# Decoder layer: self-attention, cross-attention and quantised feed-forward over eight batches

A Trainium2 kernel in raw Bass, and a series of changes to it. Each change is traced through the code, then its result is given.

The kernel runs eight batches through `over_batches`: batch 0 as "first", batches 1 to 6 in a `Fori` loop as "mid", batch 7 as "last", each with eight steps of one head pair. TensorE makes the projections, scores and transposes, ScalarE the exponentials and high parts, VectorE the maxima, low parts and norms, GpSimd the inverse roots and probability scaling, and SP issues most loads. Extra work such as the value quarters V0 and W1 to W3 goes through one PSUM tensor, `side_bank`, in the order of `TASKS`. Counting semaphores order the engines: `side_index` numbers each task's use of `side_bank`, TensorE waits for `side_free` at that number, and the first reader of that use waits for `side_full` at one more. A start-up section fills the pipeline before the first step.

## The inputs

The reference program's inputs, by name, type and shape:

~~~text
x: float32 [8, 256, 128]
ctx_1024: float32 [8, 512, 128]
L0_attn_norm_scale: float32 [128]
L0_attn_wq: float32 [128, 16, 64]
L0_attn_wk: float32 [128, 16, 64]
L0_attn_wv: float32 [128, 16, 64]
L0_attn_w_out: float32 [16, 64, 128]
L0_attn_b_out: float32 [128]
L0_xattn_Wk: float32 [128, 128]
L0_xattn_Wv: float32 [128, 128]
L0_xattn_bv: float32 [128]
L0_xattn_Wq: float32 [128, 128]
L0_xattn_bq: float32 [128]
L0_xattn_Wo: float32 [128, 128]
L0_xattn_bo: float32 [128]
L0_ffn_w1: float32 [512, 128]
L0_ffn_b1: float32 [512]
L0_ffn_w2: float32 [128, 512]
L0_ffn_b2: float32 [128]
~~~

## The kernel

This version passes the check below. Parts that the changes do not touch are left out, as marked.

~~~python
from contextlib import ExitStack
import concourse.bass as bass
from concourse import mybir
F32 = mybir.dt.float32
F32R = mybir.dt.float32r
F16 = mybir.dt.float16
ALU = mybir.AluOpType
ACT = mybir.ActivationFunctionType
X_AXIS = mybir.AxisListType.X
P = 128
LN_EPS = 1e-5
RMS_EPS = 1e-6
QUANT_EPS = 1e-8
ROUND = 1.5 * 2.0**23
HALF_BASE = 1024.0
ROUND_HALF = ROUND + 0x6400
PLACE = {(0, 0): "W2", (0, 1): "TC", (1, 0): "W1", (2, 0): "W3", (2, 1): "TX", (3, 0): "QX", (3, 1): "TH",
         (4, 0): "SX0", (4, 1): "PX0", (5, 0): "SX1", (5, 1): "PX1", (6, 0): "UX", (6, 1): "OX", (7, 0): "V0"}
PAIRS_PER_BATCH = 8
PREPARE = ["TH", "V0"]
OWN = ["W1", "W2", "W3"]
AFTER_LAST = ["UX", "OX"]
LAST_PLACE = {k: t for k, t in PLACE.items() if t not in [*PREPARE, *AFTER_LAST]}
LAST_PLACE[7, 0] = "TL"
LAST_PLACE |= {(PAIRS_PER_BATCH, n): t for n, t in enumerate(AFTER_LAST)}
PLACES = {"first": {k: t for k, t in PLACE.items() if t in [*PREPARE, *OWN]}, "mid": PLACE, "last": LAST_PLACE}
PLACES["first"].pop((0, 0))
PLACES["first"] |= {(3, 0): "XW", (5, 0): "XE"}
TASKS = {kind: [places[k] for k in sorted(places)] for kind, places in PLACES.items()}
TASKS["start"] = [*PREPARE, "V2"]
PAIRED = ["TC", "TH", "TX", "QX", "TL", "XW"]
def decoder_layer(nc, x, ctx_in, norm_scale, wq, wk, wv, w_out, b_out, xWk, xWv, xbv, xWq, xbq,
                  xWo, xbo, w1, b1, w2, b2, out):
    B, S, D = x.shape
    H, E = wq.shape[1], wq.shape[2]
    SC = ctx_in.shape[1]
    F = w1.shape[0]
    QT = S // P
    CT = SC // P
    FT = F // P
    PAIRS = H // 2
    NT = B * QT
    assert D == P and 2 * E == P and PAIRS == PAIRS_PER_BATCH and QT == 2 and CT == 4 and B == 8 and FT == 4
    ASCALE = float(E) ** -0.5
    XSCALE = float(D) ** -0.5
    CHUNKS = NT // 4
    LAST = B - 1
    def before(kind, b, counted):
        per = {k: sum(t in counted for t in tasks) for k, tasks in TASKS.items()}
        if kind == "start":
            return 0
        if kind == "first":
            return per["start"]
        if kind == "mid":
            return b * per["mid"] + (per["start"] + per["first"] - per["mid"])
        before_last = per["start"] + per["first"] + (LAST - 1) * per["mid"]
        return before_last if kind == "last" else before_last + per["last"]
    def side_before(kind, b):
        return before(kind, b, [*PREPARE, *LAST_PLACE.values(), "XW", "XE", "V2"])
    def side_index(kind, b, task):
        return side_before(kind, b) + TASKS[kind].index(task)
    def pair_index(kind, b, task):
        return before(kind, b, PAIRED) + [t for t in TASKS[kind] if t in PAIRED].index(task)
    def wait(eng, sem, value):
        if isinstance(value, int) and value <= 0:
            return
        eng.wait_ge(sem, value)
    with ExitStack() as ctx:
        def sb(name, shape, dt=F32):
            return ctx.enter_context(nc.sbuf_tensor(name, shape, dt))
        def bank(name):
            return ctx.enter_context(nc.psum_tensor(name, [P, 512], F32))
        def sem(name):
            return ctx.enter_context(nc.semaphore(name))
        ident = sb("ident", [P, P])
        ident16 = sb("ident16", [P, P], F16)
        ln_pow = sb("ln_pow", [P, QT])
        scale_d = sb("scale_d", [P, 1])
        big = sb("big", [P, FT * NT * P])
        wq_sb, wk_sb, wv_sb = (big[:, n * H * E:(n + 1) * H * E] for n in range(3))
        h_sb = big[:].rearrange("p (c t) -> p c t", c=FT)
        wqk_hi = sb("wqk_hi", [P, 2, PAIRS, P], F32R)
        wqk_lo = sb("wqk_lo", [P, 2, PAIRS, P], F32R)
        wv_hi = sb("wv_hi", [P, H * E], F32R)
        wv_lo = sb("wv_lo", [P, H * E], F32R)
        wo_sb = sb("wo_sb", [P, PAIRS, D])
        bout_row = sb("bout_row", [P, D])
# ... lines 88 to 280 left out
        def by_act(n, c):
            return c == FT - 1 or (c == FT - 2 and n % 2 == 1)
        def over_batches(eng, step):
            for j in range(PAIRS):
                step("first", 0, 0, -1, j)
            with eng.Fori(0, (B - 2) // 2) as i:
                for j in range(PAIRS):
                    step("mid", i * 2 + 1, 1, i, j)
                for j in range(PAIRS):
                    step("mid", i * 2 + 2, 0, i, j)
            for j in range(PAIRS):
                step("last", LAST, LAST % 2, (LAST - 1) // 2, j)
        def ahead(kind, j, pairs):
            return not (kind == "last" and j + pairs >= PAIRS)
        def side_at(kind, j, place):
            return PLACES[kind].get((j, place))
        block = ctx.enter_context(nc.Block())
        @block.sync
        def _(sp):
            def load_rows(b, parity):
                wait(sp, xn1_done, b - 1)
                wait(sp, xb_done, b - 1)
                sp.dma_start(x_sb[:, parity], x[bass.ds(b, 1)].rearrange("a (t p) d -> p (a t) d", p=P)
                             ).then_inc(load_x[parity], 16)
            def load_context(b, parity):
                wait(sp, ln_stats[2], b - 1)
                sp.dma_start(c_sb[:, parity], ctx_in[bass.ds(b, 1)].rearrange("a (t p) d -> p (a t) d", p=P)
                             ).then_inc(load_c[parity], 16)
            load_rows(0, 0)
            for half in range(2):
                cols = slice(half * 512, half * 512 + 512)
                sp.dma_start(wq_sb[:, cols], wq.rearrange("d h e -> d (h e)")[:, cols]).then_inc(load_wq[half], 16)
                sp.dma_start(wv_sb[:, cols], wv.rearrange("d h e -> d (h e)")[:, cols]).then_inc(load_wv[half], 16)
            load_rows(1, 1)
            sp.dma_start(wo_sb[:], w_out.rearrange("h e d -> (h e) d").rearrange("(j p) d -> p j d", p=P)
# ... lines 316 to 343 left out
        def _(pe):
            def three_passes(dst, lhs_hi, lhs_lo, rhs_hi, rhs_lo):
                nc.tensor.matmul(dst, lhs_hi, rhs_hi, start=True, stop=False)
                nc.tensor.matmul(dst, lhs_hi, rhs_lo, start=False, stop=False)
                return nc.tensor.matmul(dst, lhs_lo, rhs_hi, start=False, stop=True)
            def project_qk(pair, hp, bank):
                for n in range(2):
                    last = three_passes(bank[:, n * S:(n + 1) * S], wqk_hi[:, n, pair, :], wqk_lo[:, n, pair, :],
                                        ht_hi[:, hp], ht_lo[:, hp])
                last.then_inc(q_raw, 1)
            def scores(parity, banks=score_bank):
                for t in range(QT):
                    for n, (query, key) in enumerate(((q_hi, q_hi), (q_hi, q_lo), (q_lo, q_hi))):
                        for r in range(2):
                            rows = slice(r * E, (r + 1) * E)
                            last = nc.tensor.matmul(banks[r][:, t * S:(t + 1) * S],
                                                    query[rows, parity, 0, t * P:(t + 1) * P], key[rows, parity, 1, :],
                                                    start=(n == 0), stop=(n == 2))
                            if t == QT - 1 and n == 2:
                                last.then_inc(score_raw, 1)
            def turn_probs(slot):
# ... lines 365 to 368 left out
                last.then_inc(pT_raw, 1)
            def values(pair, slots, vp):
                for kt in range(QT):
                    for r in range(2):
                        h = 2 * pair + r
                        last = nc.tensor.matmul(o_bank[r * E:(r + 1) * E, 0:S], v_sb[:, vp, kt, h * E:(h + 1) * E],
                                                pT[:, slots[r], kt, :], start=(kt == 0), stop=(kt == QT - 1))
                last.then_inc(o_raw, 1)
            def project_out(pair):
# ... lines 378 to 381 left out
                if pair == PAIRS - 1:
                    last.then_inc(acc_raw, 1)
            def side(kind, b, p, i, task):
                wait(pe, side_free, side_index(kind, b, task))
                if task == "TH":
# ... lines 387 to 399 left out
                elif task[0] in "VW":
                    t, half = int(task[1]) // 2, int(task[1]) % 2
                    vp = p if task[0] == "V" else 1 - p
                    if kind in ("start", "first"):
                        pe.wait_ge(wv_done, half + 1)
                    rows, cols = slice(t * P, (t + 1) * P), slice(half * 512, half * 512 + 512)
                    last = three_passes(side_bank[:], ht_hi[:, vp, rows], ht_lo[:, vp, rows], wv_hi[:, cols], wv_lo[:, cols])
# ... lines 407 to 434 left out
            def step(kind, b, parity, i, j):
                g = b * PAIRS + j
                more_q, more_scores, cross = ahead(kind, j, 3), ahead(kind, j, 2), kind != "first"
                if kind == "first" and j == 1:
                    pe.wait_ge(wqk_lo_done, 4)
                if more_q:
                    project_qk((j + 3) % PAIRS, parity if j < PAIRS - 3 else 1 - parity, q_banks[(j + 3) % 2])
                if task := side_at(kind, j, 0):
                    side(kind, b, 1 - parity, i, task)
                if cross and j == 1:
                    pe.wait_ge(o_done, g - 1)
                    project_out(PAIRS - 1)
                if more_scores:
                    pe.wait_ge(q_lo_done, g + 3)
                    pe.wait_ge(exp_done, 2 if kind == "first" and j == 0 else 2 * g + 4)
                    scores(j % 2)
                pe.wait_ge(prob_done, 2 * g + 1)
                wait(pe, pT_done, 2 * g)
                turn_probs(2 * j % 8)
                if not (kind == "first" and j < 1):
                    wait(pe, o_done, g - 1)
                if j != 1 and not (kind == "first" and j < 2):
                    if j == 2:
                        wait(pe, x1_done, b)
                    if kind == "first" and j == 2:
                        pe.wait_ge(load_wo, 16)
                    project_out((j - 2) % PAIRS)
                if task := side_at(kind, j, 1):
                    side(kind, b, 1 - parity, i, task)
                if not (kind == "first" and j < 1):
                    if j == 1:
                        pe.wait_ge(side_free, side_index(kind, b, "W1"))
                    slot = 2 * (j - 1) % 4
                    values((j - 1) % PAIRS, (slot, slot + 1), 1 - parity if j == 0 else parity)
                pe.wait_ge(prob_done, 2 * g + 2)
                pe.wait_ge(pT_done, 2 * g + 1)
                turn_probs(2 * j % 8 + 1)
            def keep_warm(count, lhs, rhs, dst):
                for _ in range(count):
                    nc.tensor.matmul(dst, lhs, rhs, start=True, stop=True)
            pe.wait_ge(consts, 1)
            keep_warm(12, ident[:], ident[:], score_bank[0][:, 0:P])
            side("start", -1, 0, 0, "TH")
            pe.wait_ge(side_free, 1)
            pe.wait_ge(wqk_lo_done, 2)
            project_qk(0, 0, q_banks[0])
            project_qk(1, 0, q_banks[1])
            project_qk(2, 0, turned_bank)
            side("start", -1, 0, 0, "V0")
            pe.wait_ge(q_lo_done, 1)
            scores(0)
            pe.wait_ge(q_lo_done, 2)
            scores(1, (o_bank, acc_bank))
            side("start", -1, 0, 0, "V2")
            over_batches(pe, step)
            pe.wait_ge(pT_done, B * H)
            pe.wait_ge(o_done, B * PAIRS - 1)
            values(PAIRS - 1, (2, 3), LAST % 2)
            project_out(PAIRS - 2)
            pe.wait_ge(o_done, B * PAIRS)
            project_out(PAIRS - 1)
            for task in AFTER_LAST:
                side("last", LAST, 1 - LAST % 2, LAST // 2, task)
            def turn_rows(dst, first, count):
                for t in range(count):
                    last = nc.tensor.transpose(dst[:, t * P:(t + 1) * P], xn3_all[:, first + t, :], ident[:])
                last.then_inc(xr_raw, 1)
            pe.wait_ge(xn2_done, B)
            for t in range(QT):
                last = nc.tensor.transpose(acc_bank[:, t * P:(t + 1) * P], xn2[:, t, :], ident[:])
            last.then_inc(last_xT_raw, 1)
            pe.wait_ge(xn3_done, LAST - 1)
            turn_rows(score_bank[1], 0, 4)
            pe.wait_ge(last_xT_lo, 1)
            three_passes(o_bank[:, 0:S], c_hi[:], c_lo[:], x2T_hi[:], x2T_lo[:]).then_inc(last_qx_raw, 1)
# ... lines 510 to 512 left out
            for t in range(QT):
                if t == 1:
                    pe.wait_ge(xr_done, 1)
                rows = slice(t * P, (t + 1) * P)
                three_passes(score_bank[t][:], qx_hi[:, rows], qx_lo[:, rows], cT_hi[:], cT_lo[:]).then_inc(last_sx_raw, 1)
            pe.wait_ge(w_q_done, 2)
            for c in range(FT):
# ... lines 520 to 524 left out
            for t in range(QT):
                pe.wait_ge(last_exp_done, t + 1)
                for kt in range(CT):
                    last = nc.tensor.transpose(pT_bank[t][:, kt * P:(kt + 1) * P], x_prob[:, t, kt * P:(kt + 1) * P], ident[:])
                last.then_inc(last_px_raw, 1)
            pe.wait_ge(side_free, side_before("end", B))
# ... lines 531 to 540 left out
            def spread_max(n, dst):
                pe.wait_ge(fmax_done, n + 1)
                nc.tensor.matmul(dst, fmax[:, n:n + 1].to_broadcast([P, P]), ident[:], start=True, stop=True
                                 ).then_inc(gmax_raw, 1)
# ... lines 545 to 585 left out
        def _(act):
            def copy(dst, src, **kw):
                return nc.scalar.activation(dst, src, ACT.Copy, **kw)
            def split_hi(parity, bank):
                return copy(q_hi[:, parity].rearrange("p r q -> p (r q)"), bank[:]).then_inc(q_hi_done, 1)
            def exps(r, slot, banks=score_bank):
                for t in range(QT):
                    last = nc.scalar.activation(prob[:, slot, t, :], banks[r][:, t * S:(t + 1) * S], ACT.Exp,
                                                bias=negmax[:, slot, t:t + 1], scale=1.0,
                                                accum_out=rowsum[:, slot, t:t + 1])
                last.then_inc(exp_done, 1)
            def side(kind, b, p, task):
                if task in ("OX", "XE"):
                    return
                if task[:2] == "SX":
                    t = int(task[2])
                    act.wait_ge(x_max_done, b * 2 + (t - 1))
                    nc.scalar.activation(x_prob[:, t, :], side_bank[:], ACT.Exp, bias=x_negmax[:, t:t + 1], scale=1.0,
                                         accum_out=x_rowsum[:, t:t + 1]).then_inc(side_free, 1)
                    return
                act.wait_ge(side_full, side_index(kind, b, task) + 1)
                if task == "TH":
                    copy(ht_hi[:, p], side_bank[:, 0:S], scale=scale_d[:]).then_inc(side_hi, 1)
                elif task in ("TC", "TL"):
                    copy(cT_hi[:], side_bank[:]).then_inc(side_hi, 1)
                elif task == "XW":
                    copy(c_hi[:], side_bank[:, 0:D], scale=XSCALE).then_inc(side_hi, 1)
                elif task == "TX":
                    copy(x2T_hi[:], side_bank[:, 0:S]).then_inc(side_hi, 1)
                elif task == "QX":
                    nc.scalar.activation(qx_hi[:], side_bank[:, 0:S], ACT.Identity, bias=qx_bias[:]).then_inc(side_hi, 1)
                elif task[0] in "VW":
                    t, half = int(task[1]) // 2, int(task[1]) % 2
                    vp = p if task[0] == "V" else 1 - p
                    copy(v_sb[:, vp, t, half * 512:half * 512 + 512], side_bank[:]).then_inc(side_free, 1)
                elif task[:2] == "PX":
                    copy(x_pT[:, :, int(task[2]), :], side_bank[:].rearrange("p (k q) -> p k q", q=P)
                         ).then_inc(side_free, 1)
                else:
                    copy(uT[:], side_bank[:, 0:S]).then_inc(side_free, 1)
            def step(kind, b, parity, i, j):
# ... lines 627 to 631 left out
                if task := side_at(kind, j, 0):
                    side(kind, b, 1 - parity, task)
                if more_scores:
                    act.wait_ge(max_done, 2 * g + 5)
                    exps(0, (2 * j + 4) % 8)
                if task := side_at(kind, j, 1):
                    side(kind, b, 1 - parity, task)
                if more_scores:
                    act.wait_ge(max_done, 2 * g + 6)
                    exps(1, (2 * j + 5) % 8)
                if not (kind == "first" and j < 1):
                    act.wait_ge(o_raw, g)
                    copy(oT[:, (j - 1) % 2], o_bank[:, 0:S]).then_inc(o_done, 1)
                if kind == "last" and j == 1:
                    act.wait_ge(w_inv_done, 1)
                    for c in range(FT):
                        copy(w_t[:, c * D:(c + 1) * D], w1_sb[:, c, :], bias=ROUND, scale=w_inv[:, c:c + 1])
                    copy(w_t[:, F:2 * F], w2_sb[:], bias=ROUND, scale=w_inv[:, FT:FT + 1]).then_inc(w_t_done, 1)
            def load_keys(half):
                cols = slice(half * 512, half * 512 + 512)
                act.dma_start(wk_sb[:, cols], wk.rearrange("d h e -> d (h e)")[:, cols]).then_inc(load_wk[half], 16)
            load_keys(0)
            act.dma_start(scale_d[:], norm_scale.rearrange("(p a) -> p a", a=1)).then_inc(load_scale, 16)
            load_keys(1)
            def weights_hi(n, half):
                copy(wqk_hi[:, n, 4 * half:4 * half + 4, :],
                     (wq_sb, wk_sb)[n][:, half * 512:half * 512 + 512].rearrange("p (j d) -> p j d", d=P),
                     scale=(ASCALE, 1.0)[n]).then_inc(wqk_hi_done, 1)
            def values_hi(half):
                cols = slice(half * 512, half * 512 + 512)
                act.wait_ge(load_wv[half], 16)
                copy(wv_hi[:, cols], wv_sb[:, cols]).then_inc(wv_hi_done, 1)
            act.wait_ge(load_wk[0], 16)
            weights_hi(1, 0)
            act.wait_ge(load_wq[0], 16)
            weights_hi(0, 0)
            act.wait_ge(load_scale, 16)
            side("start", -1, 0, "TH")
            values_hi(0)
            act.wait_ge(q_raw, 1)
            split_hi(0, q_banks[0])
            act.wait_ge(q_raw, 2)
            split_hi(1, q_banks[1])
            act.wait_ge(load_wk[1], 16)
            weights_hi(1, 1)
            side("start", -1, 0, "V0")
            act.wait_ge(load_wq[1], 16)
            weights_hi(0, 1)
            act.wait_ge(q_raw, 3)
            act.wait_ge(score_raw, 2)
            split_hi(0, turned_bank)
            act.wait_ge(max_done, 1)
            exps(0, 0)
            act.wait_ge(max_done, 2)
            exps(1, 1)
            side("start", -1, 0, "V2")
            act.wait_ge(max_done, 3)
            exps(0, 2, (o_bank, acc_bank))
            act.wait_ge(max_done, 4)
            exps(1, 3, (o_bank, acc_bank))
            values_hi(1)
            over_batches(act, step)
            act.wait_ge(o_raw, B * PAIRS)
            copy(oT[:, (PAIRS - 1) % 2], o_bank[:, 0:S]).then_inc(o_done, 1)
            for task in AFTER_LAST:
                side("last", LAST, 1 - LAST % 2, task)
            def keep_rows(src, first, count, value):
                act.wait_ge(xr_raw, value)
                nc.scalar.activation(xrT[:, first * P:(first + count) * P], src[:, 0:count * P], ACT.Relu
                                     ).then_inc(xr_done, 1)
            act.wait_ge(last_xT_raw, 1)
            copy(x2T_hi[:], acc_bank[:, 0:S]).then_inc(last_xT_hi, 1)
            keep_rows(score_bank[1], 0, 4, 1)
            act.wait_ge(last_qx_raw, 1)
            nc.scalar.activation(qx_hi[:], o_bank[:, 0:S], ACT.Identity, bias=qx_bias[:]).then_inc(last_qx_hi, 1)
            keep_rows(pT_bank[0], 4, 4, 2)
            keep_rows(pT_bank[1], 8, 4, 3)
            for t in range(QT):
                act.wait_ge(x_max_done, 2 * LAST + t + 1)
                nc.scalar.activation(x_prob[:, t, :], score_bank[t][:], ACT.Exp, bias=x_negmax[:, t:t + 1], scale=1.0,
                                     accum_out=x_rowsum[:, t:t + 1]).then_inc(last_exp_done, 1)
            act.wait_ge(last_px_raw, 2)
            copy(x_pT[:, :, 1, :], pT_bank[1][:].rearrange("p (k q) -> p k q", q=P)).then_inc(last_px_odd, 1)
            for t, bank_u in enumerate((score_bank[0], side_bank)):
                act.wait_ge(last_ux_raw, t + 1)
                copy(uT[:, t * P:(t + 1) * P], bank_u[:, 0:P]).then_inc(last_ux_done, 1)
# ... lines 718 to 743 left out
        def _(dve):
            def subtract(dst, whole, hi):
                return nc.vector.tensor_tensor(dst, whole, hi.bitcast(F32), ALU.subtract)
            def split_lo(parity, bank):
                subtract(q_lo[:, parity].rearrange("p r q -> p (r q)"), bank[:],
                         q_hi[:, parity].rearrange("p r q -> p (r q)")).then_inc(q_lo_done, 1)
            def maxima(r, slot, banks=score_bank):
                nc.vector.tensor_reduce(negmax[:, slot], banks[r][:].rearrange("p (t k) -> p t k", k=S), X_AXIS,
                                        ALU.max, negate=True).then_inc(max_done, 1)
            def invert_sums(slot):
                nc.vector.reciprocal(rinv[:, slot], rowsum[:, slot]).then_inc(rinv_done, 1)
            def keep_turned(slot):
                nc.vector.tensor_copy(pT[:, slot].rearrange("p k q -> p (k q)"), turned_bank[:]).then_inc(pT_done, 1)
            def statistics(k, src, n):
                for t in range(QT):
                    last = nc.vector.bn_stats(stats[k][:, t, :], src[t])
                last.then_inc(ln_stats[k], 1)
                dve.wait_ge(ln_stats[k], n)
            def aggregate(k, n, mul, add):
                for t in range(QT):
                    last = nc.vector.bn_aggr(mv[k][:, t, :], stats[k][:, t, :])
                last.then_inc(ln_mv[k], 1)
                dve.wait_ge(ln_mv[k], n)
                nc.vector.tensor_scalar(veps[k][:], mv[k][:, :, 1], mul, add, ALU.mult, ALU.add).then_inc(ln_veps[k], 1)
            FIRST_NORM = (1.0 + RMS_EPS, RMS_EPS * LN_EPS)
            PLAIN_NORM = (1.0, LN_EPS)
            def normalise(k, dst, src, n, done):
                dve.wait_ge(ln_rstd[k], n)
                for t in range(QT):
                    last = nc.vector.tensor_scalar(dst[t], src[t], mv[k][:, t, 0:1], rstd[k][:, t:t + 1],
                                                   ALU.subtract, ALU.mult)
                last.then_inc(done, 1)
            def tiles(t3):
                return [t3[:, t, :] for t in range(QT)]
            def batch_tiles(rows, b):
                return [rows[:, bass.ds((b - 1) * QT + t, 1), :].rearrange("p a d -> p (a d)") for t in range(QT)]
            def x2_of(b):
                return batch_tiles(x2_all, b)
            def residual(b, p):
                wait(dve, x1b_done, b - 1)
                dve.wait_ge(acc_raw, b)
                dve.wait_ge(xb_done, b)
                nc.vector.tensor_tensor(x1_sb[:], acc_bank[:, 0:S].rearrange("p (t d) -> p t d", d=D), xb_sb[:, p],
                                        ALU.add).then_inc(x1_done, 1)
                dve.wait_ge(x1_done, b)
                statistics(1, tiles(x1_sb), b)
            def side(kind, b, p, task):
                n = side_index(kind, b, task)
                if task in PAIRED:
                    dve.wait_ge(side_hi, pair_index(kind, b, task) + 1)
                    if task == "TH":
                        last = nc.vector.scalar_tensor_tensor(out=ht_lo[:, p], in0=side_bank[:, 0:S], scalar=scale_d[:],
                                                              in1=ht_hi[:, p].bitcast(F32), op0=ALU.mult, op1=ALU.subtract)
                    elif task == "XW":
                        nc.vector.scalar_tensor_tensor(out=c_lo[:], in0=side_bank[:, 0:D], scalar=XSCALE,
                                                       in1=c_hi[:].bitcast(F32), op0=ALU.mult, op1=ALU.subtract
                                                       ).then_inc(xw_done, 1)
                        nc.vector.tensor_scalar(qx_bias[:], side_bank[:, D:D + 1], XSCALE, None, ALU.mult).then_inc(xw_done, 1)
                        last = nc.vector.tensor_copy(xwoT[:], side_bank[:, 2 * D:3 * D])
                    elif task in ("TC", "TL"):
                        last = subtract(cT_lo[:], side_bank[:], cT_hi[:])
                    elif task == "TX":
                        last = subtract(x2T_lo[:], side_bank[:, 0:S], x2T_hi[:])
                    else:
                        last = nc.vector.scalar_tensor_tensor(out=qx_lo[:], in0=side_bank[:, 0:S], scalar=qx_bias[:],
                                                              in1=qx_hi[:].bitcast(F32), op0=ALU.add, op1=ALU.subtract)
                    last.then_inc(side_free, 1)
                elif task == "XE":
                    dve.wait_ge(side_full, n + 1)
                    nc.vector.tensor_tensor(xout_row[:], side_bank[:, D:2 * D], xbo_row[:], ALU.add).then_inc(e_done, 1)
                    nc.vector.tensor_copy(e_sb[:], side_bank[:, 0:D]).then_inc(side_free, 1)
                elif task[:2] == "SX":
                    dve.wait_ge(side_full, n + 1)
                    t = int(task[2])
                    nc.vector.tensor_reduce(x_negmax[:, t:t + 1], side_bank[:], X_AXIS, ALU.max, negate=True
                                            ).then_inc(x_max_done, 1)
                elif task == "PX1":
                    dve.wait_ge(side_free, n)
                    nc.vector.reciprocal(x_rinv[:], x_rowsum[:]).then_inc(x_rinv_done, 1)
                elif task == "OX":
                    dve.wait_ge(side_full, n + 1)
                    dve.wait_ge(x_rinv_done, b)
                    dve.wait_ge(x1b_done, b)
                    x2 = x2_of(b)
                    for t in range(QT):
                        last = nc.vector.scalar_tensor_tensor(
                            out=x2[t], in0=side_bank[:, t * D:(t + 1) * D], scalar=x_rinv[:, t:t + 1],
                            in1=x1b_sb[:, t, :], op0=ALU.mult, op1=ALU.add)
                    last.then_inc(side_free, 1)
# ... lines 833 to 838 left out
            def weights(j):
# ... lines 840 to 849 left out
                elif j == 3:
                    dve.wait_ge(w_t_done, 1)
                    nc.vector.tensor_scalar(w1_q[:].rearrange("p c d -> p (c d)"), w_t[:, 0:F], ROUND, None, ALU.subtract
                                            ).then_inc(w_q_done, 1)
                    nc.vector.tensor_scalar(w2_q[:], w_t[:, F:2 * F].rearrange("p (f c) -> p c f", c=FT), ROUND, None,
                                            ALU.subtract).then_inc(w_q_done, 1)
            def step(kind, b, parity, i, j):
                g = b * PAIRS + j
                prepare, cross = kind != "last", kind != "first"
                more_scores = ahead(kind, j, 2)
                if ahead(kind, j, 1):
                    dve.wait_ge(exp_done, 2 * g + 4)
                    invert_sums((2 * j + 3) % 8)
                if kind == "mid" and j == PAIRS - 1:
                    aggregate(2, b, *PLAIN_NORM)
                if prepare and j == 0:
                    dve.wait_ge(load_x[1 - parity], (i + 2) * 16)
                    statistics(0, tiles(x_sb[:, 1 - parity]), b + 2)
                if cross and j == 2:
                    normalise(1, tiles(xn2), tiles(x1_sb), b, xn2_done)
                if prepare and j == 3:
                    normalise(0, tiles(xn1), tiles(x_sb[:, 1 - parity]), b + 2, xn1_done)
                if task := side_at(kind, j, 0):
                    side(kind, b, 1 - parity, task)
                if cross and j == 1:
                    residual(b, 1 - parity)
                if more_scores:
                    dve.wait_ge(score_raw, 2 * g + 5)
                    maxima(0, (2 * j + 4) % 8)
                dve.wait_ge(pT_raw, 2 * g + 1)
                keep_turned(2 * j % 4)
                if more_scores:
                    dve.wait_ge(score_raw, 2 * g + 6)
                    maxima(1, (2 * j + 5) % 8)
                if prepare and j == 0:
                    aggregate(0, b + 2, *FIRST_NORM)
                if cross and j == 1:
                    aggregate(1, b, *PLAIN_NORM)
                if ahead(kind, j, 3):
                    dve.wait_ge(q_hi_done, g + 4)
                    split_lo((j + 3) % 2, q_banks[(j + 3) % 2])
                if task := side_at(kind, j, 1):
                    side(kind, b, 1 - parity, task)
                if kind == "mid" and j == PAIRS - 2:
                    dve.wait_ge(side_free, side_index(kind, b, "OX") + 1)
                if more_scores:
                    dve.wait_ge(exp_done, 2 * g + 5)
                    invert_sums((2 * j + 4) % 8)
                dve.wait_ge(pT_raw, 2 * g + 2)
                keep_turned(2 * j % 4 + 1)
                if kind == "mid" and j == PAIRS - 2:
                    statistics(2, x2_of(b), b)
                if kind == "mid" and j == PAIRS - 1:
                    cross_norm(b)
                if kind == "last":
                    weights(j)
            dve.wait_ge(load_x[0], 16)
            statistics(0, tiles(x_sb[:, 0]), 1)
            aggregate(0, 1, *FIRST_NORM)
            def weights_lo(n, half, order):
                dve.wait_ge(wqk_hi_done, order)
                pairs = slice(4 * half, 4 * half + 4)
                nc.vector.scalar_tensor_tensor(
                    out=wqk_lo[:, n, pairs, :],
                    in0=(wq_sb, wk_sb)[n][:, half * 512:half * 512 + 512].rearrange("p (j d) -> p j d", d=P),
                    scalar=(ASCALE, 1.0)[n], in1=wqk_hi[:, n, pairs, :].bitcast(F32), op0=ALU.mult, op1=ALU.subtract
                ).then_inc(wqk_lo_done, 1)
            weights_lo(1, 0, 1)
            normalise(0, tiles(xn1), tiles(x_sb[:, 0]), 1, xn1_done)
            weights_lo(0, 0, 2)
            side("start", -1, 0, "TH")
            def values_lo(half):
                cols = slice(half * 512, half * 512 + 512)
                dve.wait_ge(wv_hi_done, half + 1)
                subtract(wv_lo[:, cols], wv_sb[:, cols], wv_hi[:, cols]).then_inc(wv_done, 1)
            values_lo(0)
            dve.wait_ge(q_hi_done, 1)
            split_lo(0, q_banks[0])
            dve.wait_ge(q_hi_done, 2)
            split_lo(1, q_banks[1])
            weights_lo(1, 1, 3)
            for h in range(2):
                dve.wait_ge(score_raw, h + 1)
                maxima(h, h)
            dve.wait_ge(q_hi_done, 3)
            split_lo(0, turned_bank)
            dve.wait_ge(score_raw, 3)
            maxima(0, 2, (o_bank, acc_bank))
            dve.wait_ge(exp_done, 1)
            invert_sums(0)
            dve.wait_ge(score_raw, 4)
            maxima(1, 3, (o_bank, acc_bank))
            dve.wait_ge(exp_done, 2)
            invert_sums(1)
            weights_lo(0, 1, 4)
            dve.wait_ge(exp_done, 3)
            invert_sums(2)
            values_lo(1)
            over_batches(dve, step)
            residual(B, LAST % 2)
            aggregate(1, B, *PLAIN_NORM)
            normalise(1, tiles(xn2), tiles(x1_sb), B, xn2_done)
            side("last", LAST, 1 - LAST % 2, "OX")
            dve.wait_ge(last_xT_hi, 1)
            subtract(x2T_lo[:], acc_bank[:, 0:S], x2T_hi[:]).then_inc(last_xT_lo, 1)
            dve.wait_ge(side_free, side_index("last", LAST, "OX") + 1)
            statistics(2, x2_of(LAST), LAST)
            aggregate(2, LAST, *PLAIN_NORM)
            dve.wait_ge(last_qx_hi, 1)
            nc.vector.scalar_tensor_tensor(out=qx_lo[:], in0=o_bank[:, 0:S], scalar=qx_bias[:], in1=qx_hi[:].bitcast(F32),
                                           op0=ALU.add, op1=ALU.subtract).then_inc(last_qx_lo, 1)
            cross_norm(LAST)
            for t in range(QT):
                dve.wait_ge(last_sx_raw, t + 1)
                nc.vector.tensor_reduce(x_negmax[:, t:t + 1], score_bank[t][:], X_AXIS, ALU.max, negate=True
                                        ).then_inc(x_max_done, 1)
            dve.wait_ge(last_px_raw, 1)
# ... lines 967 to 983 left out
            dve.wait_ge(last_x2_done, 2)
            statistics(2, x2_of(B), B)
            aggregate(2, B, *PLAIN_NORM)
            nc.vector.tensor_reduce(x2_top[:], x2_all[:, NT - QT:NT, :], X_AXIS, ALU.max).then_inc(x2_top_done, 1)
            dve.wait_ge(ln_rstd[2], B)
            dve.wait_ge(x2_top_done, 1)
            for t in range(QT):
                nc.vector.tensor_scalar(max3[:, LAST + t:LAST + t + 1], x2_top[:, t:t + 1], mv[2][:, t, 0:1],
                                        rstd[2][:, t:t + 1], ALU.subtract, ALU.mult).then_inc(max3_done, 1)
            def spread(n):
                dve.wait_ge(gmax_raw, n + 1)
# ... lines 995 to 1001 left out
                dve.wait_ge(s_inv_done, n + 1)
            def bias_columns(n, cols, done):
                nc.vector.tensor_scalar(b_t[:, cols], b_w[:, cols], s_inv[:, n:n + 1], ROUND, ALU.mult, ALU.add
                                        ).then_inc(b_t_done, 1)
                dve.wait_ge(b_t_done, n + 1)
                nc.vector.scalar_tensor_tensor(out=b_col[:, cols], in0=b_t[:, cols], scalar=ROUND, in1=w_off[:, cols],
                                               op0=ALU.subtract, op1=ALU.subtract).then_inc(done, 1)
            dve.wait_ge(max3_done, LAST + QT)
            nc.vector.tensor_reduce(fmax[:, 0:1], max3[:], X_AXIS, ALU.max).then_inc(fmax_done, 1)
# ... lines 1011 to 1013 left out
            def quantise_x(n):
                nc.vector.tensor_scalar(xrT[:, n * 512:(n + 1) * 512], xrT[:, n * 512:(n + 1) * 512], s_inv[:, 0:1],
                                        ROUND_HALF, ALU.mult, ALU.add).then_inc((xq_even, xq_odd)[n % 2], 1)
# ... lines 1017 to 1056 left out
        def _(pool):
            def inverse_root(k, n):
                pool.wait_ge(ln_veps[k], n)
                nc.gpsimd.tensor_tensor(rstd[k][:], veps[k][:], ln_pow[:], ALU.pow).then_inc(ln_rstd[k], 1)
            def add_bias(p):
                nc.gpsimd.tensor_tensor(xb_sb[:, p], x_sb[:, p], bout_row[:].unsqueeze(1).to_broadcast([P, QT, D]),
                                        ALU.add).then_inc(xb_done, 1)
            def scale_probs(slot):
                nc.gpsimd.tensor_tensor(prob[:, slot], prob[:, slot], rinv[:, slot].unsqueeze(2).to_broadcast([P, QT, S]),
                                        ALU.mult).then_inc(prob_done, 1)
            def cross_bias(b):
                pool.wait_ge(e_done, 1)
                pool.wait_ge(x1_done, b)
                wait(pool, ln_stats[2], b - 1)
                nc.gpsimd.tensor_tensor(x1b_sb[:], x1_sb[:], xout_row[:].unsqueeze(1).to_broadcast([P, QT, D]),
                                        ALU.add).then_inc(x1b_done, 1)
            def step(kind, b, parity, i, j):
                g = b * PAIRS + j
                prepare, cross = kind != "last", kind != "first"
                more_scores = ahead(kind, j, 2)
                if prepare and j == 0:
                    inverse_root(0, b + 2)
                if kind == "mid" and j == PAIRS - 1:
                    inverse_root(2, b)
                if cross and j == 1:
                    inverse_root(1, b)
                if more_scores:
                    pool.wait_ge(rinv_done, 2 * g + 5)
                    scale_probs((2 * j + 4) % 8)
                if prepare and j == 2:
                    wait(pool, x1_done, b)
                    add_bias(1 - parity)
                if cross and j == 3:
                    cross_bias(b)
                if more_scores:
                    pool.wait_ge(rinv_done, 2 * g + 6)
                    scale_probs((2 * j + 5) % 8)
            nc.gpsimd.memset(ident[:], 0.0).then_inc(consts_zero, 1)
            nc.gpsimd.memset(ln_pow[:], -0.5).then_inc(consts_zero, 1)
            pool.wait_ge(consts_zero, 2)
            nc.gpsimd.affine_select(out=ident[:], in_=ident[:], compare_op=ALU.not_equal, fill=1.0, base=0,
                                    pattern=[[-1, P]], channel_multiplier=1).then_inc(consts, 1)
            inverse_root(0, 1)
            pool.wait_ge(consts, 1)
            nc.gpsimd.tensor_copy(ident16[:], ident[:]).then_inc(consts, 1)
            for h in range(4):
                pool.wait_ge(rinv_done, h + 1)
                scale_probs(h)
            pool.wait_ge(load_cross, 16 * 8)
            nc.gpsimd.tensor_copy(xbv_wide[:], xbv_sb[:].to_broadcast([P, P])).then_inc(bv_wide_done, 1)
            pool.wait_ge(load_x[0], 16)
            add_bias(0)
            over_batches(pool, step)
            inverse_root(1, B)
            inverse_root(2, LAST)
            cross_bias(B)
            inverse_root(2, B)
_INS = ['x', 'ctx_1024', 'L0_attn_norm_scale', 'L0_attn_wq', 'L0_attn_wk', 'L0_attn_wv', 'L0_attn_w_out',
        'L0_attn_b_out', 'L0_xattn_Wk', 'L0_xattn_Wv', 'L0_xattn_bv', 'L0_xattn_Wq', 'L0_xattn_bq', 'L0_xattn_Wo',
        'L0_xattn_bo', 'L0_ffn_w1', 'L0_ffn_b1', 'L0_ffn_w2', 'L0_ffn_b2']
def kernel(**inputs):
# ... lines 1118 to 1123 left out
    for name in _INS:
        a = _np.ascontiguousarray(inputs[name])
        arrays[f"in_{name}_dram"] = a
        args.append(nc.dram_tensor(f"in_{name}_dram", a.shape, _mybir.dt.from_np(a.dtype), kind="ExternalInput").ap())
    out = nc.dram_tensor("out_0_dram", inputs["x"].shape, _mybir.dt.float32, kind="ExternalOutput").ap()
    decoder_layer(nc, *args, out)
    r = _run(nc, [arrays], core_ids=[0])
    return r.results[0]["out_0_dram"]
~~~

## The check

Each version is built for the chip and then run in the instruction-level simulator with its race detector on. The run must end, and the outputs must be finite and agree with the reference within bounds. A version can fail by a data race (a PSUM bank conflict among them), a semaphore race, a deadlock, NaN or inf, wrong values, a read of memory that it has not written, or a refusal by the build. The simulator fills memory that was never written with NaN and refuses most reads of bytes that still belong to an earlier tile.

## Change 1, to the kernel above

~~~diff
--- before.py
+++ after.py
@@ -56,7 +56,7 @@
         before_last = per["start"] + per["first"] + (LAST - 1) * per["mid"]
         return before_last if kind == "last" else before_last + per["last"]
     def side_before(kind, b):
-        return before(kind, b, [*PREPARE, *LAST_PLACE.values(), "XW", "XE", "V2"])
+        return before(kind, b, [*PREPARE, *LAST_PLACE.values(), "XW", "XE"])
     def side_index(kind, b, task):
         return side_before(kind, b) + TASKS[kind].index(task)
     def pair_index(kind, b, task):
@@ -473,19 +473,21 @@
                 for _ in range(count):
                     nc.tensor.matmul(dst, lhs, rhs, start=True, stop=True)
             pe.wait_ge(consts, 1)
-            keep_warm(12, ident[:], ident[:], score_bank[0][:, 0:P])
+            keep_warm(7, ident[:], ident[:], score_bank[0][:, 0:P])
+            pe.wait_ge(load_x[0], 16)
+            keep_warm(9, ident[:], ident[:], score_bank[0][:, 0:P])
             side("start", -1, 0, 0, "TH")
+            keep_warm(5, ident[:], ident[:], score_bank[0][:, 0:P])
             pe.wait_ge(side_free, 1)
             pe.wait_ge(wqk_lo_done, 2)
             project_qk(0, 0, q_banks[0])
             project_qk(1, 0, q_banks[1])
             project_qk(2, 0, turned_bank)
-            side("start", -1, 0, 0, "V0")
             pe.wait_ge(q_lo_done, 1)
             scores(0)
+            side("start", -1, 0, 0, "V0")
             pe.wait_ge(q_lo_done, 2)
             scores(1, (o_bank, acc_bank))
-            side("start", -1, 0, 0, "V2")
             over_batches(pe, step)
             pe.wait_ge(pT_done, B * H)
             pe.wait_ge(o_done, B * PAIRS - 1)
@@ -668,13 +670,13 @@
             act.wait_ge(load_scale, 16)
             side("start", -1, 0, "TH")
             values_hi(0)
+            act.wait_ge(load_wk[1], 16)
+            weights_hi(1, 1)
             act.wait_ge(q_raw, 1)
             split_hi(0, q_banks[0])
             act.wait_ge(q_raw, 2)
             split_hi(1, q_banks[1])
-            act.wait_ge(load_wk[1], 16)
-            weights_hi(1, 1)
-            side("start", -1, 0, "V0")
+            values_hi(1)
             act.wait_ge(load_wq[1], 16)
             weights_hi(0, 1)
             act.wait_ge(q_raw, 3)
@@ -682,14 +684,13 @@
             split_hi(0, turned_bank)
             act.wait_ge(max_done, 1)
             exps(0, 0)
+            side("start", -1, 0, "V0")
             act.wait_ge(max_done, 2)
             exps(1, 1)
-            side("start", -1, 0, "V2")
             act.wait_ge(max_done, 3)
             exps(0, 2, (o_bank, acc_bank))
             act.wait_ge(max_done, 4)
             exps(1, 3, (o_bank, acc_bank))
-            values_hi(1)
             over_batches(act, step)
             act.wait_ge(o_raw, B * PAIRS)
             copy(oT[:, (PAIRS - 1) % 2], o_bank[:, 0:S]).then_inc(o_done, 1)
@@ -862,7 +863,7 @@
                     invert_sums((2 * j + 3) % 8)
                 if kind == "mid" and j == PAIRS - 1:
                     aggregate(2, b, *PLAIN_NORM)
-                if prepare and j == 0:
+                if kind == "mid" and j == 0:
                     dve.wait_ge(load_x[1 - parity], (i + 2) * 16)
                     statistics(0, tiles(x_sb[:, 1 - parity]), b + 2)
                 if cross and j == 2:
@@ -881,6 +882,9 @@
                 if more_scores:
                     dve.wait_ge(score_raw, 2 * g + 6)
                     maxima(1, (2 * j + 5) % 8)
+                if kind == "first" and j == 0:
+                    dve.wait_ge(load_x[1], 16)
+                    statistics(0, tiles(x_sb[:, 1]), 2)
                 if prepare and j == 0:
                     aggregate(0, b + 2, *FIRST_NORM)
                 if cross and j == 1:
@@ -918,16 +922,11 @@
             normalise(0, tiles(xn1), tiles(x_sb[:, 0]), 1, xn1_done)
             weights_lo(0, 0, 2)
             side("start", -1, 0, "TH")
-            def values_lo(half):
-                cols = slice(half * 512, half * 512 + 512)
-                dve.wait_ge(wv_hi_done, half + 1)
-                subtract(wv_lo[:, cols], wv_sb[:, cols], wv_hi[:, cols]).then_inc(wv_done, 1)
-            values_lo(0)
+            weights_lo(1, 1, 3)
             dve.wait_ge(q_hi_done, 1)
             split_lo(0, q_banks[0])
             dve.wait_ge(q_hi_done, 2)
             split_lo(1, q_banks[1])
-            weights_lo(1, 1, 3)
             for h in range(2):
                 dve.wait_ge(score_raw, h + 1)
                 maxima(h, h)
@@ -941,10 +940,9 @@
             maxima(1, 3, (o_bank, acc_bank))
             dve.wait_ge(exp_done, 2)
             invert_sums(1)
-            weights_lo(0, 1, 4)
             dve.wait_ge(exp_done, 3)
             invert_sums(2)
-            values_lo(1)
+            weights_lo(0, 1, 4)
             over_batches(dve, step)
             residual(B, LAST % 2)
             aggregate(1, B, *PLAIN_NORM)
@@ -1099,6 +1097,13 @@
             inverse_root(0, 1)
             pool.wait_ge(consts, 1)
             nc.gpsimd.tensor_copy(ident16[:], ident[:]).then_inc(consts, 1)
+            def values_lo(half):
+                cols = slice(half * 512, half * 512 + 512)
+                pool.wait_ge(wv_hi_done, half + 1)
+                nc.gpsimd.tensor_tensor(wv_lo[:, cols], wv_sb[:, cols], wv_hi[:, cols].bitcast(F32), ALU.subtract
+                                        ).then_inc(wv_done, 1)
+            values_lo(0)
+            values_lo(1)
             for h in range(4):
                 pool.wait_ge(rinv_done, h + 1)
                 scale_probs(h)
~~~

The change rearranges the start-up: `V2` is no longer issued or counted, `V0` follows `scores(0)`, `values_lo` moves to GpSimd, and warm-up matmuls and the second batch's `statistics` are re-placed. Two things are to be checked: whether each quarter of `v_sb` for batch 0 is written before `values` reads it, and whether `wv_done` reaches its awaited counts without a cycle of waits.

Batch 0 needs four quarters of `v_sb[:, 0]`: V0 covers t 0 half 0, W1 t 0 half 1, W3 t 1 half 1. The quarter t 1 half 0 belongs to V2 or W2. V2's calls are deleted on TensorE and ScalarE, and `PLACES["first"].pop((0, 0))` still takes W2 out of batch 0. In step j = 1 TensorE waits for `side_free` at `side_index(kind, b, "W1")`, now 2 because V2 is uncounted; TH and V0 reach it. Then `values(0, (0, 1), 0)` runs. Its kt = 0 matmuls read V0's quarter; at kt = 1, h = 0 it reads `v_sb[:, 0, 1, 0:64]`, which was left unwritten.

GpSimd's `values_lo` calls wait for `wv_hi_done` 1 and 2. ScalarE reaches `values_hi(1)` after `q_raw` 2, which rests on `side_free` 1 and `wqk_lo_done` 2 from VectorE. VectorE's `normalise` needs `inverse_root(0, 1)`, ahead of `values_lo` on GpSimd. `scale_probs` feeds none of this, so `wv_done` reaches 1 for V0 and 2 for W1.

Nothing stops the start-up, and TensorE arrives at the read of unwritten `v_sb`.

Verdict: it reads memory that it has not written, or goes out of bounds.

Result: the version read memory that it had not written, or went out of bounds.

~~~text
RuntimeError: Attempt to read data for sbuf tensor v_sb (id: 36) accessed memory that's uninitialized
~~~

## Change 2, to the kernel above

~~~diff
--- before.py
+++ after.py
@@ -24,10 +24,9 @@
 LAST_PLACE[7, 0] = "TL"
 LAST_PLACE |= {(PAIRS_PER_BATCH, n): t for n, t in enumerate(AFTER_LAST)}
 PLACES = {"first": {k: t for k, t in PLACE.items() if t in [*PREPARE, *OWN]}, "mid": PLACE, "last": LAST_PLACE}
-PLACES["first"].pop((0, 0))
 PLACES["first"] |= {(3, 0): "XW", (5, 0): "XE"}
 TASKS = {kind: [places[k] for k in sorted(places)] for kind, places in PLACES.items()}
-TASKS["start"] = [*PREPARE, "V2"]
+TASKS["start"] = [*PREPARE]
 PAIRED = ["TC", "TH", "TX", "QX", "TL", "XW"]
 def decoder_layer(nc, x, ctx_in, norm_scale, wq, wk, wv, w_out, b_out, xWk, xWv, xbv, xWq, xbq,
                   xWo, xbo, w1, b1, w2, b2, out):
@@ -480,12 +479,11 @@
             project_qk(0, 0, q_banks[0])
             project_qk(1, 0, q_banks[1])
             project_qk(2, 0, turned_bank)
-            side("start", -1, 0, 0, "V0")
             pe.wait_ge(q_lo_done, 1)
             scores(0)
+            side("start", -1, 0, 0, "V0")
             pe.wait_ge(q_lo_done, 2)
             scores(1, (o_bank, acc_bank))
-            side("start", -1, 0, 0, "V2")
             over_batches(pe, step)
             pe.wait_ge(pT_done, B * H)
             pe.wait_ge(o_done, B * PAIRS - 1)
@@ -668,13 +666,13 @@
             act.wait_ge(load_scale, 16)
             side("start", -1, 0, "TH")
             values_hi(0)
+            act.wait_ge(load_wk[1], 16)
+            weights_hi(1, 1)
             act.wait_ge(q_raw, 1)
             split_hi(0, q_banks[0])
             act.wait_ge(q_raw, 2)
             split_hi(1, q_banks[1])
-            act.wait_ge(load_wk[1], 16)
-            weights_hi(1, 1)
-            side("start", -1, 0, "V0")
+            values_hi(1)
             act.wait_ge(load_wq[1], 16)
             weights_hi(0, 1)
             act.wait_ge(q_raw, 3)
@@ -682,14 +680,13 @@
             split_hi(0, turned_bank)
             act.wait_ge(max_done, 1)
             exps(0, 0)
+            side("start", -1, 0, "V0")
             act.wait_ge(max_done, 2)
             exps(1, 1)
-            side("start", -1, 0, "V2")
             act.wait_ge(max_done, 3)
             exps(0, 2, (o_bank, acc_bank))
             act.wait_ge(max_done, 4)
             exps(1, 3, (o_bank, acc_bank))
-            values_hi(1)
             over_batches(act, step)
             act.wait_ge(o_raw, B * PAIRS)
             copy(oT[:, (PAIRS - 1) % 2], o_bank[:, 0:S]).then_inc(o_done, 1)
@@ -862,7 +859,7 @@
                     invert_sums((2 * j + 3) % 8)
                 if kind == "mid" and j == PAIRS - 1:
                     aggregate(2, b, *PLAIN_NORM)
-                if prepare and j == 0:
+                if kind == "mid" and j == 0:
                     dve.wait_ge(load_x[1 - parity], (i + 2) * 16)
                     statistics(0, tiles(x_sb[:, 1 - parity]), b + 2)
                 if cross and j == 2:
@@ -881,6 +878,9 @@
                 if more_scores:
                     dve.wait_ge(score_raw, 2 * g + 6)
                     maxima(1, (2 * j + 5) % 8)
+                if kind == "first" and j == 0:
+                    dve.wait_ge(load_x[1], 16)
+                    statistics(0, tiles(x_sb[:, 1]), 2)
                 if prepare and j == 0:
                     aggregate(0, b + 2, *FIRST_NORM)
                 if cross and j == 1:
@@ -918,16 +918,11 @@
             normalise(0, tiles(xn1), tiles(x_sb[:, 0]), 1, xn1_done)
             weights_lo(0, 0, 2)
             side("start", -1, 0, "TH")
-            def values_lo(half):
-                cols = slice(half * 512, half * 512 + 512)
-                dve.wait_ge(wv_hi_done, half + 1)
-                subtract(wv_lo[:, cols], wv_sb[:, cols], wv_hi[:, cols]).then_inc(wv_done, 1)
-            values_lo(0)
+            weights_lo(1, 1, 3)
             dve.wait_ge(q_hi_done, 1)
             split_lo(0, q_banks[0])
             dve.wait_ge(q_hi_done, 2)
             split_lo(1, q_banks[1])
-            weights_lo(1, 1, 3)
             for h in range(2):
                 dve.wait_ge(score_raw, h + 1)
                 maxima(h, h)
@@ -941,10 +936,9 @@
             maxima(1, 3, (o_bank, acc_bank))
             dve.wait_ge(exp_done, 2)
             invert_sums(1)
-            weights_lo(0, 1, 4)
             dve.wait_ge(exp_done, 3)
             invert_sums(2)
-            values_lo(1)
+            weights_lo(0, 1, 4)
             over_batches(dve, step)
             residual(B, LAST % 2)
             aggregate(1, B, *PLAIN_NORM)
@@ -1099,6 +1093,13 @@
             inverse_root(0, 1)
             pool.wait_ge(consts, 1)
             nc.gpsimd.tensor_copy(ident16[:], ident[:]).then_inc(consts, 1)
+            def values_lo(half):
+                cols = slice(half * 512, half * 512 + 512)
+                pool.wait_ge(wv_hi_done, half + 1)
+                nc.gpsimd.tensor_tensor(wv_lo[:, cols], wv_sb[:, cols], wv_hi[:, cols].bitcast(F32), ALU.subtract
+                                        ).then_inc(wv_done, 1)
+            values_lo(0)
+            values_lo(1)
             for h in range(4):
                 pool.wait_ge(rinv_done, h + 1)
                 scale_probs(h)
~~~

The change drops `V2` from the start-up tasks, keeps `W2` in the first batch, issues `V0` after `scores(0)`, moves `values_lo` to GpSimd, and reorders start-up work on ScalarE and VectorE. Two things are to be checked: whether GpSimd's waits on `wv_hi_done` ahead of `scale_probs` close no cycle, and whether `side_index` matches the order of `side_bank` uses on every engine.

GpSimd's `values_lo(0)` and `values_lo(1)` wait for `wv_hi_done` 1 and 2. ScalarE raises them in `values_hi(0)`, after TH, and `values_hi(1)`, after `q_raw` 2. That count rests on `side_free` 1 and `wqk_lo_done` 2 from VectorE, whose `normalise` needs `inverse_root(0, 1)`, ahead of `values_lo` on GpSimd. `weights_hi(1, 1)` adds only `load_wk[1]`. The output of `scale_probs` is first awaited in TensorE's `step`. The waits run one way, and `wv_done` serves V0 and W2 at 1, W1 and W3 at 2.

Start holds TH, V0 (indices 0, 1); first holds W2, W1, W3, XW, TH, XE, V0 (2 to 8). "V2" in the counted list matches no task. `before("mid", 1, ...)` is 14 + (2 + 7 - 14) = 9, the next index. TensorE issues V0 after `scores(0)`, ScalarE copies it after `exps(0, 0)`, and both precede W2.

Before `values(0, ...)` TensorE waits for `side_free` 3: TH, V0 and W2 are finished, so both half-0 quarters are written. The moved `statistics(0, ..., 2)` still precedes `aggregate(0, 2, ...)`.

Verdict: it passes the check.

Result: the version passed the check.

## Change 3, on top of change 2

This one passes the check and is taken as given; later changes start from it.

~~~diff
--- before.py
+++ after.py
@@ -55,7 +55,7 @@
         before_last = per["start"] + per["first"] + (LAST - 1) * per["mid"]
         return before_last if kind == "last" else before_last + per["last"]
     def side_before(kind, b):
-        return before(kind, b, [*PREPARE, *LAST_PLACE.values(), "XW", "XE", "V2"])
+        return before(kind, b, [*PREPARE, *LAST_PLACE.values(), "XW", "XE"])
     def side_index(kind, b, task):
         return side_before(kind, b) + TASKS[kind].index(task)
     def pair_index(kind, b, task):
@@ -472,8 +472,11 @@
                 for _ in range(count):
                     nc.tensor.matmul(dst, lhs, rhs, start=True, stop=True)
             pe.wait_ge(consts, 1)
-            keep_warm(12, ident[:], ident[:], score_bank[0][:, 0:P])
+            keep_warm(7, ident[:], ident[:], score_bank[0][:, 0:P])
+            pe.wait_ge(load_x[0], 16)
+            keep_warm(9, ident[:], ident[:], score_bank[0][:, 0:P])
             side("start", -1, 0, 0, "TH")
+            keep_warm(5, ident[:], ident[:], score_bank[0][:, 0:P])
             pe.wait_ge(side_free, 1)
             pe.wait_ge(wqk_lo_done, 2)
             project_qk(0, 0, q_banks[0])
~~~

## Change 4, on top of change 3

~~~diff
--- before.py
+++ after.py
@@ -881,9 +881,6 @@
                 if more_scores:
                     dve.wait_ge(score_raw, 2 * g + 6)
                     maxima(1, (2 * j + 5) % 8)
-                if kind == "first" and j == 0:
-                    dve.wait_ge(load_x[1], 16)
-                    statistics(0, tiles(x_sb[:, 1]), 2)
                 if prepare and j == 0:
                     aggregate(0, b + 2, *FIRST_NORM)
                 if cross and j == 1:
~~~

The change deletes the wait on `load_x[1]` and the call `statistics(0, tiles(x_sb[:, 1]), 2)` from VectorE's step for `kind == "first"` and `j == 0`. Two things are to be checked: whether `normalise` reads `x_sb[:, 1]` only after its load has landed, and whether `ln_stats[0]` reaches the count that each later `statistics(0, ...)` call waits for.

In batch 0, `normalise(0, tiles(xn1), tiles(x_sb[:, 1 - parity]), b + 2, xn1_done)` at j = 3 waits for `ln_rstd[0]` 2. `aggregate(0, 2, ...)` and `inverse_root(0, 2)` still supply it, working from batch 0's `stats`. The direct wait on `load_x[1]` is gone. The statistics are stale, but that blocks no queue; wrong values would show only in the comparison after the end.

`statistics` increments `ln_stats[k]` once, then executes `dve.wait_ge(ln_stats[k], n)`. The start-up call takes `ln_stats[0]` to 1. In batch 1, step j = 0, the next call passes n = b + 2 = 3 and raises the count to 2. VectorE waits for 3, and its next increment lies behind that wait.

The others follow: GpSimd's `inverse_root(0, 3)` sees `ln_veps[0]` at 2; ScalarE needs `max_done` 21 and has 20; TensorE needs `pT_done` 17 and has 16. All of these come from VectorE, so the machine deadlocks.

Verdict: it deadlocks.

Result: the version deadlocked.

~~~text
DeadlockException: Deadlock detected!
simulate(): machine quiescent with 30 timeline(s) still parked — deadlock:
  core 0 I-2236: parked on DeviceAcquire { device: Engine { engine: Activation, component: WAIT_STAGE }, role: OTHER, parts: DeviceParts { mask: 65535, mode: 0 } }
  core 0 I-2236: parked on SemWait { wait: SyncWait { sync_type: semaphore, id: 141, ant_name: Some("max_done"), wait_mode: sem_ge_reg, wait_value: None, wait_reg: Some("Activation_tmp_2233") }, receive_overhead_ns: 8 }
  core 0 I-2237: parked on DeviceAcquire { device: Engine { engine: Activation, component: WAIT_STAGE }, role: OTHER, parts: DeviceParts { mask: 65535, mode: 0 } }
  core 0 I-2239: parked on DeviceAcquire { device: Engine { engine: Activation, component: WAIT_STAGE }, role: OTHER, parts: DeviceParts { mask: 65535, mode: 0 } }
[cut]
~~~
